# A change to a kernel

A Trainium2 kernel in raw Bass. Each change is traced through the code before it is run; then its result is given, and at the end why.

## The kernel

This version passes the check below. Lines that stand in the diff are not repeated here, as marked.

~~~python
import numpy as np
import concourse.bass as bass
from concourse import mybir
from contextlib import ExitStack
P = 128
TOKENS = 128
HALF = 512
def done(t):
    return t + 1
def at(i, n):
    return isinstance(i, int) and i == n
def wait(engine, sem, value):
    if isinstance(value, int) and value <= 0:
        return
    engine.wait_ge(sem, value)
class Piece:
    def __init__(self, shared, width, start, end):
        self.x = slice(start, end)
        lead = shared if start == 0 else 0
        self.own = slice(lead, lead + end - start)
        self.bank = slice(0, lead + end - start)
        self.w = slice(0 if start == 0 else shared + start, shared + end)
def cut(shared, width, edges):
    return [Piece(shared, width, a, b) for a, b in zip(edges, edges[1:])]
class Chain:
    def __init__(self, engine, sem, n):
        self.engine, self.sem, self.n, self.at = engine, sem, n, 0
    def begin(self, t):
        self.t, self.at = t, 0
    def link(self, instruction):
        self.at += 1
        assert self.at <= self.n
        instruction.then_inc(self.sem, 1)
        self.engine.wait_ge(self.sem, self.t * self.n + self.at)
def build(nc, x, W0, A0, Wr, B0, Wc, A2, B2, W3, bias3, A3, B3, lang_ids, ids, out):
    F32, F32R, I32, U32 = mybir.dt.float32, mybir.dt.float32r, mybir.dt.int32, mybir.dt.uint32
    ACT = mybir.ActivationFunctionType
    ALU = mybir.AluOpType
    TILES = x.shape[0]
    KB = W0.shape[1]
    D = W0.shape[2]
    RANK = B2.shape[3]
    EXPERTS = Wr.shape[2]
    ER = EXPERTS * RANK
    BT = TOKENS // Wc.shape[1]
    TB = Wc.shape[1]
    BR = BT * RANK
    BANDS = P // BR
    HL = ER + EXPERTS
    HALVES = D // HALF
    D3W = 2 * BR
    PIECES0 = cut(HL, D, (0, 256, 640, D))
    PIECES3 = cut(D3W, D, (0, 320, 672, D))
    KH = KB // HALVES
    LANG_BIAS, SCALE0, SCALE3 = 5.0, 2.0, 2.0
    STAGES = 4
    CH_W0, CH_B0, CH_W3, CHUNKS = 0, KB, KB + 1, 2 * KB + 1
    LANG, COND, AD2, AD3 = range(4)
    ctx = ExitStack()
    with ctx:
        def sb(name, shape, dt=F32):
            return ctx.enter_context(nc.sbuf_tensor(name, shape, dt))
        def pair(name, shape):
            return [sb(f"{name}_hi", shape, F32R), sb(f"{name}_lo", shape, F32R)]
        stage_ctx = ExitStack()
        stage = [stage_ctx.enter_context(nc.sbuf_tensor(f"stage{s}", [P, D], F32)) for s in range(STAGES)]
        stage_ctx.close()
        x3 = pair("x3", [P, KB, TOKENS])
        up3 = sb("up3", [P, D], F32R)
        outb = sb("outb", [P, D])
        w0 = pair("w0", [P, KB, HL + D])
        b0 = pair("b0", [P, D])
        w3 = [sb("w3_hi", [P, KB, D3W + D], F32R),
              sb("w3_lo", [P, KB, D], F32R)]
        d3 = w3[0][:, :, 0:D3W].rearrange("p k (c b r) -> p k c b r", c=2, b=BT)
# ... lines 76 to 87 stand in the diff
        ident = sb("ident", [P, P])
# ... lines 89 to 102 stand in the diff
        hgT = pair("hgT", [P, TOKENS])
        lg = sb("lg", [P, EXPERTS])
        top = sb("top", [P, 8])
        topi = sb("topi", [P, 8], U32)
        topf = sb("topf", [P, 2])
        gdiff = sb("gdiff", [P, 1])
        gexp = sb("gexp", [P, 1])
        gden = sb("gden", [P, 1])
        grec = sb("grec", [P, 1])
        gw = sb("gw", [P, 2])
        gsel = sb("gsel", [P, 2, EXPERTS])
        gates = sb("gates", [P, EXPERTS])
        def bank(name):
            return ctx.enter_context(nc.psum_tensor(name, [P, HALF], F32))
        ps_x1 = [bank(f"ps_x1_{n}") for n in range(len(PIECES0))]
        ps_x23 = [bank(f"ps_x23_{h}") for h in range(HALVES)]
        ps_out = [bank(f"ps_out_{n}") for n in range(len(PIECES3))]
        ps_hl, ps_d3 = ps_x1[0], ps_out[0]
        ps_h2, ps_h3T, ps_hgT = ps_x1[1], ps_x1[1], ps_out[1]
        hi, lo = 0, 1
        def sem(name):
            return ctx.enter_context(nc.semaphore(name))
        def sems(name, n=HALVES):
            return [sem(f"{name}{h}") for h in range(n)]
        ld_x, ld_mix, ld_d2, ld_up2, ld_d3, ld_up3 = map(sem, ("ld_x", "ld_mix", "ld_d2", "ld_up2", "ld_d3", "ld_up3"))
        ld_ids, ld_lang, ld_bias, ld_a0, ld_wr = map(sem, ("ld_ids", "ld_lang", "ld_bias", "ld_a0", "ld_wr"))
        ld_stage = [sem(f"ld_stage{s}") for s in range(STAGES)]
        st_out = sem("st_out")
# ... lines 131 to 147 stand in the diff
            with engine.Fori(2, TILES - 1) as i:
                step(i, True, True, True)
            step(TILES - 1, True, True, False)
            step(TILES, False, True, False)
        block = ctx.enter_context(nc.Block())
        @block.sync
        def _(sp):
            ids_at = ids_sb[:, :].rearrange("o (w t b) -> o w t b", w=3, b=BT)
            def load_x(t):
                wait(sp, dve_x, done(t - 1))
# ... lines 158 to 183 stand in the diff
                sp.dma_start(stage[n % STAGES][:, :], src).then_inc(ld_stage[n % STAGES], 16)
            load_x(0)
            sp.dma_start(upraw[:, :].rearrange("p (k e) -> p k e", k=KB), A0).then_inc(ld_a0, 16)
            sp.dma_start(wrraw[:, :, :], Wr).then_inc(ld_wr, 16)
            for n in range(STAGES):
                load_chunk(n)
            sp.dma_start(ids_sb[:, :], ids[None, :]).then_inc(ld_ids, 16)
            sp.dma_start(lang_sb[:, :], lang_ids[None, :].to_broadcast([P, TILES * BT])).then_inc(ld_lang, 16)
            for n in range(STAGES, CH_W3):
                load_chunk(n)
            load_x(1)
# ... lines 195 to 222 stand in the diff
                    load_down(i + 1, AD3, d3raw, A3, dve_d3, ld_d3)
                if back:
                    for made in dve_out:
                        wait(sp, made, done(i - 1))
                    sp.dma_start(out[i - 1], outb[:, :]).then_inc(st_out, 16)
            for i in (0, 1):
                step(i, True, i > 0, True)
            with sp.Fori(2, TILES - 2) as i:
                step(i, True, True, True)
            step(TILES - 2, True, True, True)
            step(TILES - 1, True, True, False)
            step(TILES, False, True, False)
            wait(sp, st_out, 16 * TILES)
        @block.gpsimd
        def _(pool):
            chain = Chain(pool, pool_const, CONSTS)
            chain.begin(0)
            chain.link(nc.gpsimd.memset(ident[:, :], 0.0))
            chain.link(nc.gpsimd.affine_select(out=ident[:, :], in_=ident[:, :], compare_op=ALU.not_equal, fill=1.0, base=0,
                                               pattern=[[-1, P]], channel_multiplier=1))
# ... lines 243 to 254 stand in the diff
                s = stage[n % STAGES]
                wait(pool, ld_stage[n % STAGES], 16 * (n // STAGES + 1))
                nc.gpsimd.tensor_tensor(out=s[:, own], in0=s[:, own], in1=ident[:, :], op=ALU.add).then_inc(pool_w, 1)
            def mix_identity(t):
                wait(pool, ld_mix, 16 * BT * done(t))
                wait(pool, pe_x2[1], done(t - 1))
                nc.gpsimd.tensor_tensor(out=mix[:, :], in0=mixraw[:, :], in1=ident[:, :], op=ALU.add).then_inc(pool_mix, 1)
            for k in range(KB):
                add_identity(CH_W0 + k)
            mix_identity(0)
            for k in range(STAGES):
                add_identity(CH_W3 + k)
            mix_identity(1)
            for k in range(STAGES, KB):
                add_identity(CH_W3 + k)
            with pool.Fori(2, TILES) as t:
                mix_identity(t)
        @block.scalar
        def _(act):
            def round_to(dst, src):
                return nc.scalar.activation(dst, src, ACT.Copy)
            def chunk_hi(n):
                if n == CH_B0:
                    wait(act, ld_stage[n % STAGES], 16 * (n // STAGES + 1))
                else:
                    wait(act, pool_w, n + 1 if n < CH_B0 else n)
                dst = w0[hi][:, n, HL:] if n < CH_B0 else b0[hi][:, :] if n == CH_B0 else w3[hi][:, n - CH_W3, D3W:]
                round_to(dst, stage[n % STAGES][:, :]).then_inc(act_w, 1)
            def x_hi(t):
# ... lines 284 to 303 stand in the diff
            wait(act, ld_wr, 16)
            round_to(w0[hi][:, :, ER:HL], wrraw[:, :, :]).then_inc(act_w0d, 1)
            for n in range(CH_W0, CH_W3):
                chunk_hi(n)
            def step(i, front, back, more):
# ... lines 309 to 327 stand in the diff
                        round_to(x3[hi][:, h * KH:(h + 1) * KH, :], ps_x23[h][:, :].rearrange("p (k t) -> p k t", k=KH)).then_inc(act_x3[h], 1)
# ... lines 329 to 357 stand in the diff
            def rest(dst, src, rounded):
                return nc.vector.tensor_tensor(out=dst, in0=src, in1=rounded.bitcast(F32), op=ALU.subtract)
            def chunk_lo(n):
                wait(dve, act_w, n + 1)
                src = stage[n % STAGES][:, :]
                if n < CH_B0:
                    i = rest(w0[lo][:, n, HL:], src, w0[hi][:, n, HL:])
                elif n == CH_B0:
                    i = rest(b0[lo][:, :], src, b0[hi][:, :])
                else:
                    i = rest(w3[lo][:, n - CH_W3, :], src, w3[hi][:, n - CH_W3, D3W:])
                i.then_inc(dve_w, 1)
# ... lines 370 to 389 stand in the diff
                chain.begin(t)
                chain.link(nc.vector.tensor_scalar(hpart[:, :], ps_d3[:, BR:2 * BR], SCALE3, None, ALU.mult))
                for b in range(BT):
# ... lines 393 to 401 stand in the diff
                chain.begin(t)
                chain.link(nc.vector.tensor_tensor(out=lg[:, :], in0=ps_hl[:, ER:HL], in1=rbias[:, t, :], op=ALU.add))
                meanwhile()
                chain.link(nc.vector.max(top[:, :], lg[:, :]))
                nc.vector.tensor_tensor(out=gdiff[:, :], in0=top[:, 1:2], in1=top[:, 0:1], op=ALU.subtract).then_inc(dve_diff, 1)
                chain.link(nc.vector.max_index(topi[:, :], top[:, :], lg[:, :]))
                chain.link(nc.vector.tensor_copy(topf[:, :], topi[:, 0:2]))
                wait(dve, act_exp, done(t))
                chain.link(nc.vector.tensor_scalar(gden[:, :], gexp[:, :], 1.0, None, ALU.add))
                chain.link(nc.vector.reciprocal(grec[:, :], gden[:, :]))
                chain.link(nc.vector.tensor_scalar(gw[:, 0:1], grec[:, :], SCALE0, None, ALU.mult))
                chain.link(nc.vector.tensor_scalar(gw[:, 1:2], gexp[:, :], gw[:, 0:1], None, ALU.mult))
                for j in range(2):
                    chain.link(nc.vector.tensor_scalar(gsel[:, j, :], iota_e[:, :], topf[:, j:j + 1], gw[:, j:j + 1],
                                                       ALU.is_equal, ALU.mult))
                chain.link(nc.vector.tensor_tensor(out=gates[:, :], in0=gsel[:, 0, :], in1=gsel[:, 1, :], op=ALU.add))
                nc.vector.tensor_tensor(out=hg[:, :, :], in0=ps_hl[:, 0:ER].rearrange("p (e r) -> p e r", r=RANK),
# ... lines 419 to 425 stand in the diff
            rest(w0[lo][:, :, 0:ER], upraw[:, :].rearrange("p (k e) -> p k e", k=KB), w0[hi][:, :, 0:ER])
            rest(w0[lo][:, :, ER:HL], wrraw[:, :, :], w0[hi][:, :, ER:HL]).then_inc(dve_w0d, 1)
            for n in range(CH_W0, CH_W0 + 2):
# ... lines 429 to 436 stand in the diff
                setup.link(nc.vector.tensor_copy(lang_f[rows, :], lang_at[rows, b, :]))
            setup.link(nc.vector.tensor_tensor(out=rbias[:, :, :], in0=lang_f[:, :, None].to_broadcast([P, TILES, EXPERTS]),
                                               in1=iota_e[:, None, :].to_broadcast([P, TILES, EXPERTS]), op=ALU.is_equal))
            setup.link(nc.vector.tensor_scalar(rbias[:, :, :], rbias[:, :, :], LANG_BIAS, None, ALU.mult))
            for n in range(CH_W0 + 2, CH_W3):
# ... lines 442 to 456 stand in the diff
                        own = slice(h * KH, (h + 1) * KH)
                        rest(x3[lo][:, own, :], ps_x23[h][:, :].rearrange("p (k t) -> p k t", k=KH), x3[hi][:, own, :]).then_inc(dve_x3[h], 1)
# ... lines 459 to 479 stand in the diff
                        nc.vector.tensor_tensor(out=outb[:, piece.x], in0=ps_out[n][:, piece.own], in1=bias_row[:, piece.x],
                                                op=ALU.add).then_inc(dve_out[n], 1)
            steps(dve, step)
        @block.tensor
        def _(pe):
            PASSES = ((hi, hi), (hi, lo), (lo, hi))
            def layer0(f, n, ks):
                piece = PIECES0[n]
                for k in ks:
                    for m, (a, c) in enumerate(PASSES):
                        last = nc.tensor.matmul(ps_x1[n][:, piece.bank], xT[a][:, k, :], w0[c][:, k, piece.w],
                                                start=k == 0 and m == 0, stop=k == KB - 1 and m == len(PASSES) - 1)
                return last
            def layer3(b, n):
                piece = PIECES3[n]
                wait(pe, dve_out[n], done(b - 1))
                for k in range(KB):
                    if at(b, 0) and n == 0:
                        wait(pe, dve_w, CH_W3 + k + 1)
                    for m, (a, c) in enumerate(PASSES):
                        bank, w = (piece.bank, piece.w) if c == hi else (piece.own, piece.x)
                        last = nc.tensor.matmul(ps_out[n][:, bank], x3[a][:, k, :], w3[c][:, k, w],
                                                start=k == 0 and m == 0, stop=k == KB - 1 and m == len(PASSES) - 1)
                return last
            wait(pe, pool_const, CONSTS)
            wait(pe, dve_w0d, 1)
            def step(i, front, back, more):
                f, b = i, 0 if at(i, 1) else i - 1
                if front:
                    wait(pe, dve_x, done(f))
                    wait(pe, act_x1[0], done(f - 1))
                    wait(pe, dve_hg, done(f - 1))
                if at(i, 0):
                    for k in range(KB):
                        wait(pe, dve_w, CH_W0 + k + 1)
                        for n in range(len(PIECES0)):
                            last = layer0(f, n, (k,))
                            if n == 0 and k == KB - 1:
                                last.then_inc(pe_hl, 1)
                    last.then_inc(pe_xT, 1)
                elif front:
                    layer0(f, 0, range(KB)).then_inc(pe_hl, 1)
                if back:
                    wait(pe, dve_h2T, done(b))
                    wait(pe, dve_up2, done(b))
                    for h in range(HALVES):
                        for k in range(KH):
                            last = nc.tensor.matmul(ps_x23[h][:, k * TOKENS:(k + 1) * TOKENS],
                                                    up2[:, (h * KH + k) * P:(h * KH + k + 1) * P], h2T[:, :],
                                                    start=False, stop=k == KH - 1, skip_group_check=True)
                        last.then_inc(pe_x3[h], 1)
                if front and back:
                    for n in (1, 2):
                        wait(pe, act_x1[n], done(f - 1))
                        layer0(f, n, range(KH) if n == 2 else range(KB))
                if front:
                    wait(pe, dve_hg, done(f))
                    wait(pe, dve_out[1], done(i - 2))
                    nc.tensor.transpose(ps_hgT[:, 0:TOKENS], hg[:, :, :].rearrange("p e r -> p (e r)"), ident[:, :]).then_inc(pe_hgT, 1)
                    if back:
                        layer0(f, 2, range(KH, KB)).then_inc(pe_xT, 1)
                    wait(pe, dve_hgT, done(f))
                    if at(f, 0):
                        wait(pe, dve_w, CH_B0 + 1)
                    for n, piece in enumerate(PIECES0):
                        for m, (a, c) in enumerate(PASSES):
                            last = nc.tensor.matmul(ps_x1[n][:, piece.own], hgT[a][:, :], b0[c][:, piece.x],
                                                    start=False, stop=m == len(PASSES) - 1, skip_group_check=True)
                        last.then_inc(pe_x1[n], 1)
                if back:
                    for h in range(HALVES):
                        wait(pe, dve_x3[h], done(b))
                    wait(pe, dve_d3, done(b))
                    layer3(b, 0).then_inc(pe_d3, 1)
                    layer3(b, 1)
                if front:
                    for n in range(len(PIECES0)):
# ... lines 557 to 570 stand in the diff
                    layer3(b, 2)
                    wait(pe, act_h3T, done(b))
                    wait(pe, dve_up3, done(b))
                    for n, piece in enumerate(PIECES3):
                        nc.tensor.matmul(ps_out[n][:, piece.own], h3T[:, :], up3[:, piece.x],
# ... lines 576 to 586 stand in the diff
           L1_cond_weights, L2_cond_A, L2_cond_B, L3_cond_W, L3_cond_b, L3_cond_lora_As, L3_cond_lora_Bs):
    import concourse.bacc as bacc
    from concourse.bass_utils import run_bass_kernel_spmd
    def a(v):
        return np.asarray(v)
    def contiguous(v):
        return np.ascontiguousarray(v)
    B, S, D = x.shape
    KB, TILES = D // P, B * S // TOKENS
    def by_block(m):
        m = a(m)
        m = m.reshape(m.shape[:-2] + (KB, P, m.shape[-1]))
        return contiguous(np.swapaxes(m, -3, -2))
    E, R, _ = L0_cond_A.shape
    arrays = {
        "x": by_block(np.swapaxes(a(x).reshape(TILES, TOKENS, D), 1, 2)),
        "w0": by_block(a(L0_cond_W).T),
        "a0": by_block(a(L0_cond_A).reshape(E * R, D).T),
        "wr": by_block(a(L0_cond_Wr).T),
        "b0": contiguous(a(L0_cond_B).transpose(0, 2, 1).reshape(E * R, D)),
        "wc": contiguous(a(L1_cond_weights)),
        "a2": contiguous(a(L2_cond_A).transpose(0, 2, 1)),
        "b2": by_block(a(L2_cond_B).transpose(0, 2, 1)),
        "w3": by_block(a(L3_cond_W).T),
        "bias3": contiguous(a(L3_cond_b)),
        "a3": by_block(a(L3_cond_lora_As)),
        "b3": contiguous(a(L3_cond_lora_Bs)),
        "lang_ids": contiguous(a(itok_B_0_7)),
        "ids": np.concatenate([a(itok_B_0_15), a(itok_B_4_50), a(itok_B_0_23)]),
    }
    nc = bacc.Bacc("TRN2", target_bir_lowering=False, num_devices=1)
    args = [nc.dram_tensor(n, v.shape, mybir.dt.from_np(v.dtype), kind="ExternalInput").ap() for n, v in arrays.items()]
    out = nc.dram_tensor("out", (TILES, TOKENS, D), mybir.dt.float32, kind="ExternalOutput").ap()
    build(nc, *args, out)
    r = run_bass_kernel_spmd(nc, [arrays], core_ids=[0])
    return r.results[0]["out"].reshape(B, S, D)
~~~

## The check

Each version is built for the chip and then run in the instruction-level simulator with its race detector on. The run must end, and the outputs must be finite and agree with the reference within bounds. A version can fail by a data race, a semaphore race, a deadlock, NaN or inf, wrong values, a read of memory that it has not written, or a refusal by the build. The simulator fills memory that was never written with NaN and refuses most reads of bytes that still belong to an earlier tile. The race detector takes semaphore waits and drains, with what follows from them, as order. Queue order serves between TensorE's matmuls and transposes, except in the row-tile case below; on another engine it does not order a compute instruction's write after an earlier compute instruction's read, whatever the distance. It also counts as data races, when nothing orders them, two engines on one PSUM bank and 32-partition quadrant, reads included; two matmuls from different row tiles of one tiling mode into one bank and quadrant; and two Pool instructions in which different Q7 cores both read or both write the same 16 partitions, the cores being counted from each operand's start partition. A wait on an engine's compute instruction covers its earlier compute instructions. Most reads of SBUF or PSUM bytes last written under another tensor's name are refused, padding included.

## Change 1, to the kernel above

~~~diff
--- before.py
+++ after.py
@@ -76,12 +76,15 @@
         bias_row = sb("bias_row", [P, D])
         xraw = sb("xraw", [P, KB, TOKENS])
         xT = pair("xT", [P, KB, TOKENS])
-        x12 = sb("x12", [P, D])
+        with nc.sbuf_tensor("x1", [P, D], F32) as x1:
+            pass
+        x2 = pair("x2", [P, D])
         upraw = sb("upraw", [P, D])
+        up2raw, up3raw = upraw[0:BR, :], upraw[BR:2 * BR, :]
         up2 = sb("up2", [P, D], F32R)
         d2raw = sb("d2raw", [P, BT, KB, RANK])
         d3raw = sb("d3raw", [P, BT, KB, RANK])
-        d2 = sb("d2", [P, KB, BT, BANDS, RANK])
+        d2 = sb("d2", [P, KB, 2, BT, RANK], F32R)
         mixraw = sb("mixraw", [P, P])
         mix = sb("mix", [P, P])
         wrraw = sb("wrraw", [P, KB, EXPERTS])
@@ -89,14 +92,13 @@
         ids_sb = sb("ids_sb", [1, 3 * TILES * BT], I32)
         lang_sb = sb("lang_sb", [P, TILES * BT], I32)
         lang_f = sb("lang_f", [P, TILES])
-        part_no = sb("part_no", [P, 1], I32)
-        h_sign = sb("h_sign", [P, 1])
-        band_sign = sb("band_sign", [P, 1])
+        own_batch = sb("own_batch", [BR, BT, TB])
         iota_e = sb("iota_e", [P, EXPERTS])
         rbias = sb("rbias", [P, TILES, EXPERTS])
         hpart = sb("hpart", [P, BR])
         hsum = sb("hsum", [P, BT, RANK])
-        hstack = sb("hstack", [P, BT, BANDS, RANK], F32R)
+        hstack = sb("hstack", [P, BANDS, BT, RANK], F32R)
+        h2 = sb("h2", [BR, TOKENS])
         h2T = sb("h2T", [P, TOKENS], F32R)
         h3T = sb("h3T", [P, TOKENS], F32R)
         hg = sb("hg", [P, EXPERTS, RANK])
@@ -131,17 +133,18 @@
         pe_hl, pe_xT, pe_hgT, pe_d2, pe_d3, pe_h3T = map(sem, ("pe_hl", "pe_xT", "pe_hgT", "pe_d2", "pe_d3", "pe_h3T"))
         pe_x2, pe_x3 = map(sems, ("pe_x2", "pe_x3"))
         pe_x1, pe_out = sems("pe_x1", len(PIECES0)), sems("pe_out", len(PIECES3))
-        act_w, act_w0d, act_x, act_exp, act_d2, act_up2, act_d3, act_up3, act_hgT, act_h2T, act_h3T = map(
-            sem, ("act_w", "act_w0d", "act_x", "act_exp", "act_d2", "act_up2", "act_d3", "act_up3", "act_hgT", "act_h2T", "act_h3T"))
+        act_w, act_w0d, act_x, act_exp, act_d2, act_up2, act_d3, act_up3, act_hgT, act_fold, act_h2T, act_h3T = map(
+            sem, ("act_w", "act_w0d", "act_x", "act_exp", "act_d2", "act_up2", "act_d3", "act_up3", "act_hgT", "act_fold", "act_h2T", "act_h3T"))
         act_x2, act_x3 = map(sems, ("act_x2", "act_x3"))
         act_x1 = sems("act_x1", len(PIECES0))
-        dve_w, dve_w0d, dve_x, dve_diff, dve_hg, dve_up2, dve_d3, dve_up3, dve_hgT, dve_h2T, dve_h3 = map(
-            sem, ("dve_w", "dve_w0d", "dve_x", "dve_diff", "dve_hg", "dve_up2", "dve_d3", "dve_up3", "dve_hgT", "dve_h2T", "dve_h3"))
-        dve_x3 = sems("dve_x3")
+        dve_w, dve_w0d, dve_x, dve_diff, dve_hg, dve_up2, dve_d3, dve_up3, dve_hgT, dve_d2, dve_own, dve_h2T, dve_h3 = map(
+            sem, ("dve_w", "dve_w0d", "dve_x", "dve_diff", "dve_hg", "dve_up2", "dve_d3", "dve_up3", "dve_hgT", "dve_d2", "dve_own", "dve_h2T", "dve_h3"))
+        dve_x2, dve_x3 = map(sems, ("dve_x2", "dve_x3"))
         dve_out = sems("dve_out", len(PIECES3))
         pool_const, pool_w, pool_mix = map(sem, ("pool_const", "pool_w", "pool_mix"))
-        ch_setup, ch_gate, ch_h3 = map(sem, ("ch_setup", "ch_gate", "ch_h3"))
-        CONSTS = 10
+        ch_setup, ch_gate, ch_h2, ch_h3 = map(sem, ("ch_setup", "ch_gate", "ch_h2", "ch_h3"))
+        EARLY = CH_W3 + 4
+        CONSTS = 8
         def steps(engine, step):
             for i in (0, 1):
                 step(i, True, i > 0, True)
@@ -158,26 +161,17 @@
                 sp.dma_start(xraw[:, :, :], x[t]).then_inc(ld_x, 16)
             def index(which, t, b, n):
                 return sp.value_load(ids_at[0:1, which - 1, t, b:b + 1], min_val=0, max_val=n - 1)
-            def load_mix(t):
-                wait(sp, pool_mix, done(t - 1))
-                for b in range(BT):
-                    own = slice(b * TB, (b + 1) * TB)
-                    sp.dma_start(mixraw[own, own], Wc[index(COND, t, b, Wc.shape[0])]).then_inc(ld_mix, 16)
-            def load_down(t, which, raw, table, free, arrived):
+            def load_chosen(t, which, table, into, free, arrived):
+                chosen = [index(which, t, b, table.shape[0]) for b in range(BT)]
                 wait(sp, free, done(t - 1))
                 for b in range(BT):
-                    sp.dma_start(raw[:, b, :, :], table[index(which, t, b, table.shape[0])]).then_inc(arrived, 16)
-            def load_up(t, which, table, arrived):
-                for b in range(BT):
-                    src = table[index(which, t, b, table.shape[0])]
-                    sp.dma_start(upraw[b * P // BT:(b + 1) * P // BT, :],
-                                 src[None, :, :].to_broadcast([BANDS, RANK, D])).then_inc(arrived, 16)
-            def load_up2(t):
-                wait(sp, dve_up3, done(t - 1))
-                load_up(t, AD2, A2, ld_up2)
-            def load_up3(t):
-                wait(sp, dve_up2, done(t))
-                load_up(t, AD3, B3, ld_up3)
+                    sp.dma_start(into(b), table[chosen[b]]).then_inc(arrived, 16)
+            def load_mix(t):
+                load_chosen(t, COND, Wc, lambda b: mixraw[b * TB:(b + 1) * TB, b * TB:(b + 1) * TB], pool_mix, ld_mix)
+            def load_down(t, which, raw, table, free, arrived):
+                load_chosen(t, which, table, lambda b: raw[:, b, :, :], free, arrived)
+            def load_up(t, which, raw, table, free, arrived):
+                load_chosen(t, which, table, lambda b: raw[b * RANK:(b + 1) * RANK, :], free, arrived)
             def load_chunk(n):
                 wait(sp, dve_w, n - STAGES + 1)
                 src = W0[:, n] if n < CH_B0 else B0 if n == CH_B0 else W3[:, n - CH_W3]
@@ -195,28 +189,24 @@
             wait(sp, ld_ids, 16)
             wait(sp, pool_const, CONSTS)
             load_mix(0)
-            load_down(0, AD2, d2raw, B2, act_d2, ld_d2)
+            load_down(0, AD2, d2raw, B2, dve_d2, ld_d2)
+            wait(sp, dve_w0d, 1)
+            load_up(0, AD2, up2raw, A2, dve_up2, ld_up2)
             load_down(0, AD3, d3raw, A3, dve_d3, ld_d3)
-            wait(sp, dve_w0d, 1)
-            load_up2(0)
             for n in range(CH_W3, CH_W3 + STAGES):
                 load_chunk(n)
+            sp.dma_start(bias_row[:, :], bias3[None, :].to_broadcast([P, D])).then_inc(ld_bias, 16)
             def step(i, front, back, more):
-                if front and not at(i, 0):
-                    load_up2(i)
+                if front:
+                    load_up(i, AD3, up3raw, B3, dve_up3, ld_up3)
                 if more:
                     load_mix(i + 1)
                 if at(i, 0):
-                    for n in range(CH_W3 + STAGES, CH_W3 + STAGES + 2):
+                    for n in range(CH_W3 + STAGES, CHUNKS):
                         load_chunk(n)
                 if more:
-                    load_down(i + 1, AD2, d2raw, B2, act_d2, ld_d2)
-                if front:
-                    load_up3(i)
-                if at(i, 0):
-                    for n in range(CH_W3 + STAGES + 2, CHUNKS):
-                        load_chunk(n)
-                    sp.dma_start(bias_row[:, :], bias3[None, :].to_broadcast([P, D])).then_inc(ld_bias, 16)
+                    load_down(i + 1, AD2, d2raw, B2, dve_d2, ld_d2)
+                    load_up(i + 1, AD2, up2raw, A2, dve_up2, ld_up2)
                 if more and not (isinstance(i, int) and i + 2 >= TILES):
                     load_x(i + 2)
                 if more:
@@ -243,12 +233,12 @@
             chain.link(nc.gpsimd.memset(mixraw[:, :], 0.0))
             chain.link(nc.gpsimd.iota(iota_e[:, :], pattern=[[1, EXPERTS]], base=0, channel_multiplier=0,
                                       allow_small_or_imprecise_dtypes=True))
-            chain.link(nc.gpsimd.memset(band_sign[:, :], 0.0))
-            for b in range(BT):
-                chain.link(nc.gpsimd.memset(band_sign[b * TB + TB // 2:(b + 1) * TB, :], -1.0))
             chain.link(nc.gpsimd.memset(hsum[:, :, :], 0.0))
-            chain.link(nc.gpsimd.memset(h2T[:, :].bitcast(F32), 0.0))
-            chain.link(nc.gpsimd.iota(part_no[:, :], pattern=[[0, 1]], base=0, channel_multiplier=1))
+            chain.link(nc.gpsimd.memset(own_batch[:, :, :], 1.0))
+            chain.link(nc.gpsimd.affine_select(out=own_batch[:, :, :], in_=own_batch[:, :, :], compare_op=ALU.is_ge, fill=0.0,
+                                               base=0, pattern=[[-RANK, BT], [0, TB]], channel_multiplier=1))
+            chain.link(nc.gpsimd.affine_select(out=own_batch[:, :, :], in_=own_batch[:, :, :], compare_op=ALU.is_ge, fill=0.0,
+                                               base=RANK - 1, pattern=[[RANK, BT], [0, TB]], channel_multiplier=-1))
             def add_identity(n):
                 k = n - CH_W0 if n < CH_B0 else n - CH_W3
                 own = slice(k * P, (k + 1) * P)
@@ -284,20 +274,19 @@
                 wait(act, ld_x, 16 * done(t))
                 wait(act, pe_xT, done(t - 1))
                 round_to(xT[hi][:, :, :], xraw[:, :, :]).then_inc(act_x, 1)
-            def down2(t):
-                wait(act, ld_d2, 16 * BT * done(t))
-                wait(act, pe_d2, done(t - 1))
-                for b in range(BT):
-                    last = round_to(d2[:, :, b, :, :], d2raw[:, b, :, None, :].to_broadcast([P, KB, BANDS, RANK]))
-                last.then_inc(act_d2, 1)
-            def down3_hi(t):
-                wait(act, ld_d3, 16 * BT * done(t))
-                wait(act, pe_d3, done(t - 1))
-                round_to(d3[:, :, hi, :, :].rearrange("p k b r -> p b k r"), d3raw[:, :, :, :]).then_inc(act_d3, 1)
-            def up_hi(t, arrived, free, dst, made):
+            def down_hi(t, arrived, free, dst, raw, made):
                 wait(act, arrived, 16 * BT * done(t))
                 wait(act, free, done(t - 1))
-                round_to(dst[:, :], upraw[:, :]).then_inc(made, 1)
+                round_to(dst[:, :, hi, :, :].rearrange("p k b r -> p b k r"), raw[:, :, :, :]).then_inc(made, 1)
+            def up_hi(t, arrived, free, dst, raw, made):
+                wait(act, arrived, 16 * BT * done(t))
+                wait(act, free, done(t - 1))
+                for band in (0, 1):
+                    last = round_to(dst[band * BR:(band + 1) * BR, :], raw)
+                last.then_inc(made, 1)
+            def exp_top(t):
+                wait(act, dve_diff, done(t))
+                nc.scalar.activation(gexp[:, :], gdiff[:, :], ACT.Exp).then_inc(act_exp, 1)
             x_hi(0)
             wait(act, ld_a0, 16)
             round_to(w0[hi][:, :, 0:ER], upraw[:, :].rearrange("p (k e) -> p k e", k=KB)).then_inc(act_w0d, 1)
@@ -309,19 +298,21 @@
                 f, b = i, i - 1
                 if back:
                     wait(act, pe_d2, done(b))
-                    for n in range(BT):
-                        own = slice(n * TB, (n + 1) * TB)
-                        last = round_to(h2T[own, own], ps_h2[own, own])
+                    round_to(h2[:, :], ps_h2[BR:2 * BR, 0:TOKENS]).then_inc(act_fold, 1)
+                    wait(act, dve_own, done(b))
+                    for band in (0, 2):
+                        last = round_to(h2T[band * BR:(band + 1) * BR, :], h2[:, :])
                     last.then_inc(act_h2T, 1)
-                    if at(i, 1):
-                        wait(act, dve_w, CHUNKS)
-                    up_hi(b, ld_up3, pe_out[-1], up3, act_up3)
-                if front:
-                    wait(act, dve_diff, done(f))
-                    nc.scalar.activation(gexp[:, :], gdiff[:, :], ACT.Exp).then_inc(act_exp, 1)
-                if at(i, 0):
-                    chunk_hi(CH_W3)
-                    chunk_hi(CH_W3 + 1)
+                if at(i, 1):
+                    chunk_hi(EARLY)
+                    exp_top(f)
+                    for n in range(EARLY + 1, CHUNKS):
+                        chunk_hi(n)
+                    wait(act, dve_w, CHUNKS)
+                if back:
+                    up_hi(b, ld_up3, pe_out[-1], up3, up3raw, act_up3)
+                if front and not at(i, 1):
+                    exp_top(f)
                 if back:
                     for h in range(HALVES):
                         wait(act, pe_x3[h], done(b))
@@ -329,29 +320,24 @@
                 if front:
                     wait(act, pe_hgT, done(f))
                     round_to(hgT[hi][:, :], ps_hgT[:, 0:TOKENS]).then_inc(act_hgT, 1)
-                    down2(f)
-                    up_hi(f, ld_up2, pe_x3[1], up2, act_up2)
-                if at(i, 0):
-                    chunk_hi(CH_W3 + 2)
-                    chunk_hi(CH_W3 + 3)
-                if front:
+                    down_hi(f, ld_d2, pe_d2, d2, d2raw, act_d2)
                     for n, piece in enumerate(PIECES0):
                         wait(act, pe_x1[n], done(f))
-                        round_to(x12[:, piece.x], ps_x1[n][:, piece.own]).then_inc(act_x1[n], 1)
+                        round_to(x1[:, piece.x], ps_x1[n][:, piece.own]).then_inc(act_x1[n], 1)
                 if more:
                     x_hi(i + 1)
-                if front:
-                    down3_hi(f)
                 if back:
                     wait(act, pe_h3T, done(b))
                     round_to(h3T[:, :], ps_h3T[:, 0:TOKENS]).then_inc(act_h3T, 1)
                 if front:
                     for h in range(HALVES):
                         wait(act, pe_x2[h], done(f))
-                        round_to(x12[:, h * HALF:(h + 1) * HALF], ps_x23[h][:, :]).then_inc(act_x2[h], 1)
+                        round_to(x2[hi][:, h * HALF:(h + 1) * HALF], ps_x23[h][:, :]).then_inc(act_x2[h], 1)
+                    up_hi(f, ld_up2, pe_x3[1], up2, up2raw, act_up2)
+                    down_hi(f, ld_d3, pe_d3, d3, d3raw, act_d3)
                 if at(i, 0):
-                    for k in range(4, KB):
-                        chunk_hi(CH_W3 + k)
+                    for n in range(CH_W3, EARLY):
+                        chunk_hi(n)
             steps(act, step)
         @block.vector
         def _(dve):
@@ -370,20 +356,25 @@
             def x_lo(t):
                 wait(dve, act_x, done(t))
                 rest(xT[lo][:, :, :], xraw[:, :, :], xT[hi][:, :, :]).then_inc(dve_x, 1)
-            def down3_lo(t):
-                wait(dve, act_d3, done(t))
-                rest(d3[:, :, lo, :, :].rearrange("p k b r -> p b k r"), d3raw[:, :, :, :],
-                     d3[:, :, hi, :, :].rearrange("p k b r -> p b k r")).then_inc(dve_d3, 1)
-            def up_lo(t, rounded, dst, made):
+            def down_lo(t, rounded, dst, raw, made):
                 wait(dve, rounded, done(t))
-                nc.vector.scalar_tensor_tensor(out=dst[:, :], in0=dst[:, :].bitcast(F32), scalar=band_sign[:, :], in1=upraw[:, :],
-                                               op0=ALU.mult, op1=ALU.add).then_inc(made, 1)
+                rest(dst[:, :, lo, :, :].rearrange("p k b r -> p b k r"), raw[:, :, :, :],
+                     dst[:, :, hi, :, :].rearrange("p k b r -> p b k r")).then_inc(made, 1)
+            def up_lo(t, rounded, dst, raw, beside, made):
+                wait(dve, rounded, done(t))
+                for band in (2, 3):
+                    last = rest(dst[band * BR:(band + 1) * BR, :], raw, dst[beside * BR:(beside + 1) * BR, :])
+                last.then_inc(made, 1)
+            def h2_sum(t, chain):
+                wait(dve, act_fold, done(t))
+                chain.begin(t)
+                chain.link(nc.vector.tensor_tensor(out=h2[:, :], in0=ps_h2[0:BR, 0:TOKENS], in1=h2[:, :], op=ALU.add))
+                nc.vector.tensor_tensor(out=h2[:, :], in0=h2[:, :], in1=own_batch[:, :, :].rearrange("p b t -> p (b t)"),
+                                        op=ALU.mult).then_inc(dve_own, 1)
             def h2_lo(t):
                 wait(dve, act_h2T, done(t))
-                for b in range(BT):
-                    own = slice(b * TB, (b + 1) * TB)
-                    last = nc.vector.scalar_tensor_tensor(out=h2T[own, own], in0=h2T[own, own].bitcast(F32), scalar=h_sign[own, :],
-                                                          in1=ps_h2[own, own], op0=ALU.mult, op1=ALU.add)
+                for band in (1, 3):
+                    last = rest(h2T[band * BR:(band + 1) * BR, :], h2[:, :], h2T[0:BR, :])
                 last.then_inc(dve_h2T, 1)
             def h3_stack(t, chain):
                 wait(dve, pe_d3, done(t))
@@ -393,9 +384,9 @@
                     rows, cols = slice(b * TB, (b + 1) * TB), slice(b * RANK, (b + 1) * RANK)
                     chain.link(nc.vector.scalar_tensor_tensor(out=hsum[rows, b, :], in0=ps_d3[rows, cols], scalar=SCALE3,
                                                               in1=hpart[rows, cols], op0=ALU.mult, op1=ALU.add))
-                whole = hsum[:, :, None, :].to_broadcast([P, BT, BANDS // 2, RANK])
-                chain.link(nc.vector.tensor_copy(hstack[:, :, 0::2, :], whole))
-                nc.vector.tensor_tensor(out=hstack[:, :, 1::2, :], in0=whole, in1=hstack[:, :, 0::2, :].bitcast(F32),
+                whole = hsum[:, None, :, :].to_broadcast([P, BANDS // 2, BT, RANK])
+                chain.link(nc.vector.tensor_copy(hstack[:, 0::2, :, :], whole))
+                nc.vector.tensor_tensor(out=hstack[:, 1::2, :, :], in0=whole, in1=hstack[:, 0::2, :, :].bitcast(F32),
                                         op=ALU.subtract).then_inc(dve_h3, 1)
             def gate(t, chain, meanwhile):
                 wait(dve, pe_hl, done(t))
@@ -419,7 +410,8 @@
                                         in1=gates[:, :, None].to_broadcast([P, EXPERTS, RANK]), op=ALU.mult).then_inc(dve_hg, 1)
             gate_chain = Chain(dve, ch_gate, 11)
             h3_chain = Chain(dve, ch_h3, 4)
-            setup = Chain(dve, ch_setup, 6)
+            h2_chain = Chain(dve, ch_h2, 1)
+            setup = Chain(dve, ch_setup, 4)
             setup.begin(0)
             x_lo(0)
             wait(dve, act_w0d, 2)
@@ -429,8 +421,6 @@
                 chunk_lo(n)
             wait(dve, ld_lang, 16)
             wait(dve, pool_const, CONSTS)
-            setup.link(nc.vector.tensor_scalar(part_no[:, :], part_no[:, :], RANK, None, ALU.bitwise_and))
-            setup.link(nc.vector.tensor_scalar(h_sign[:, :], part_no[:, :], -1.0 / RANK, None, ALU.mult))
             lang_at = lang_sb[:, :].rearrange("p (t b) -> p b t", b=BT)
             for b in range(BT):
                 rows = slice(b * TB, (b + 1) * TB)
@@ -442,15 +432,22 @@
                 chunk_lo(n)
             def step(i, front, back, more):
                 f, b = i, i - 1
-                if back:
+                def meanwhile():
+                    if at(i, 1):
+                        chunk_lo(EARLY)
+                    elif back:
+                        up_lo(b, act_up3, up3, up3raw, 1, dve_up3)
+                if back:
+                    h2_sum(b, h2_chain)
                     h2_lo(b)
                 if front:
-                    gate(f, gate_chain, lambda: up_lo(b, act_up3, up3, dve_up3) if back else None)
-                elif back:
-                    up_lo(b, act_up3, up3, dve_up3)
-                if at(i, 0):
-                    chunk_lo(CH_W3)
-                    chunk_lo(CH_W3 + 1)
+                    gate(f, gate_chain, meanwhile)
+                else:
+                    meanwhile()
+                if at(i, 1):
+                    for n in range(EARLY + 1, CHUNKS):
+                        chunk_lo(n)
+                    up_lo(b, act_up3, up3, up3raw, 1, dve_up3)
                 if back:
                     for h in range(HALVES):
                         wait(dve, act_x3[h], done(b))
@@ -459,21 +456,24 @@
                 if front:
                     wait(dve, act_hgT, done(f))
                     rest(hgT[lo][:, :], ps_hgT[:, 0:TOKENS], hgT[hi][:, :]).then_inc(dve_hgT, 1)
-                    up_lo(f, act_up2, up2, dve_up2)
-                if at(i, 0):
-                    chunk_lo(CH_W3 + 2)
-                    chunk_lo(CH_W3 + 3)
+                    down_lo(f, act_d2, d2, d2raw, dve_d2)
                 if back:
                     h3_stack(b, h3_chain)
                 if more:
                     x_lo(i + 1)
                 if front:
-                    down3_lo(f)
+                    for h in range(HALVES):
+                        wait(dve, act_x2[h], done(f))
+                        own = slice(h * HALF, (h + 1) * HALF)
+                        rest(x2[lo][:, own], ps_x23[h][:, :], x2[hi][:, own]).then_inc(dve_x2[h], 1)
+                    up_lo(f, act_up2, up2, up2raw, 0, dve_up2)
+                    down_lo(f, act_d3, d3, d3raw, dve_d3)
                 if at(i, 0):
-                    for k in range(4, KB):
-                        chunk_lo(CH_W3 + k)
-                    wait(dve, ld_bias, 16)
-                if back:
+                    for n in range(CH_W3, EARLY):
+                        chunk_lo(n)
+                if back:
+                    if at(b, 0):
+                        wait(dve, ld_bias, 16)
                     wait(dve, st_out, 16 * done(b - 1))
                     for n, piece in enumerate(PIECES3):
                         wait(dve, pe_out[n], done(b))
@@ -557,14 +557,14 @@
                         wait(pe, act_x1[n], done(f))
                 if back:
                     wait(pe, dve_h3, done(b))
-                    nc.tensor.transpose(ps_h3T[:, 0:TOKENS], hstack[:, :, :, :].rearrange("p b c r -> p (b c r)").bitcast(F32),
+                    nc.tensor.transpose(ps_h3T[:, 0:TOKENS], hstack[:, :, :, :].rearrange("p c b r -> p (c b r)").bitcast(F32),
                                         ident[:, :]).then_inc(pe_h3T, 1)
                 if front:
                     wait(pe, pool_mix, done(f))
                     for h in range(HALVES):
                         for k in range(KH):
                             last = nc.tensor.matmul(ps_x23[h][:, k * TOKENS:(k + 1) * TOKENS],
-                                                    x12[:, (h * KH + k) * P:(h * KH + k + 1) * P], mix[:, :],
+                                                    x1[:, (h * KH + k) * P:(h * KH + k + 1) * P], mix[:, :],
                                                     start=k == 0, stop=False, skip_group_check=True)
                         last.then_inc(pe_x2[h], 1)
                 if back:
@@ -576,11 +576,13 @@
                                          start=False, stop=True, skip_group_check=True).then_inc(pe_out[n], 1)
                 if front:
                     for h in range(HALVES):
-                        wait(pe, act_x2[h], done(f))
-                    wait(pe, act_d2, done(f))
+                        wait(pe, dve_x2[h], done(f))
+                    wait(pe, dve_d2, done(f))
                     for k in range(KB):
-                        last = nc.tensor.matmul(ps_h2[:, 0:TOKENS], d2[:, k, :, :, :].rearrange("p b c r -> p (b c r)"),
-                                                x12[:, k * TOKENS:(k + 1) * TOKENS], start=k == 0, stop=k == KB - 1)
+                        for a in (hi, lo):
+                            last = nc.tensor.matmul(ps_h2[0:D3W, 0:TOKENS], d2[:, k, :, :, :].rearrange("p c b r -> p (c b r)"),
+                                                    x2[a][:, k * TOKENS:(k + 1) * TOKENS],
+                                                    start=k == 0 and a == hi, stop=k == KB - 1 and a == lo)
                     last.then_inc(pe_d2, 1)
             steps(pe, step)
 def kernel(x, itok_B_0_7, itok_B_0_15, itok_B_4_50, itok_B_0_23, L0_cond_W, L0_cond_Wr, L0_cond_A, L0_cond_B,
~~~

### Trace

1. The hunks, in order.
   - SBUF: `x12` becomes `x1`, opened and closed at once, then the pair `x2`. `upraw` gets views `up2raw` and `up3raw`. `d2` becomes F32R [P, KB, 2, BT, RANK]. `own_batch` and `h2` appear; `part_no`, `h_sign` and `band_sign` go. `hstack` puts bands first.
   - Semaphores: `act_fold`, `dve_d2`, `dve_own`, `dve_x2`, `ch_h2`; `EARLY`; `CONSTS` 10 to 8.
   - SP: `load_chosen`, split up loads, new chunk order, earlier bias load.
   - Pool: constants.
   - ACT: `down_hi`, `up_hi`, `exp_top`, fold, chunks 13 on in step 1, `x2[hi]`.
   - DVE: `down_lo`, `up_lo`, `h2_sum`, `h2_lo`, `meanwhile`, `x2[lo]`, setup chain 4.
   - PE: `hstack` order, `x1` in mix, d2 matmuls over both halves of `x2`.

2. Shapes. The old Pool chain had 8+BT links for `CONSTS = 10`, so BT=2 and TB=64. Four bands and 128 partitions give RANK=16, BR=32. D=1024 with KB=8 gives CH_W3=9, CHUNKS=17, EARLY=13. The new Pool links are two for `ident`, then `mixraw`, `iota_e`, `hsum`, and three for `own_batch`: 8, as the constant says. Setup has BT+2=4 links. h3 has 1+2+1=4.

3. Space is near the limit, so bytes per partition, with ER=128 and 8 experts. x3, up3, outb 16384; w0 74240; b0 8192; w3 34816+32768; bias_row, xraw 8192; xT 8192; x2 8192; upraw, up2 8192; the raw downs 2048; d2 2048; mix pair 1024; wrraw 256; ident 512: 205056. own_batch, h2, h2T, h3T, hg, hstack 3072, hgT 1024, hpart, hsum 256, iota 32, gate scraps about 384: 209824. Tables by tile add about 68 bytes times TILES. The Trainium skill gives about 208 KiB, so up to about 44 tiles fit. TILES is not printed; this is a leftover risk, and no overflow is shown.

4. Does `x2_hi` lie on `x1`? The immediate close puts it on the same bytes, so each tile alternates names. ACT writes `x1` for f after `pe_x1[n]` done(f), which PE signals after the d2 matmuls of f-1. PE had waited `dve_x2[h]` there, so the DVE reads of `x2[hi]` are covered too. ACT writes `x2[hi]` half h after `pe_x2[h]`, whose matmuls read exactly that half of `x1`. Mix waits `act_x1[n]` for all pieces, and these rewrite all 1024 columns under the right name. At f=0 there is no earlier user.

5. Is `x2[lo]` ordered? DVE waits `act_x2[h]`, which follows `pe_x2[h]` of f, which follows the d2 matmuls of f-1. Its PSUM read of `ps_x23[h]` comes after ACT's read, and PE touches that bank again only in x3, after `dve_h2T`. No bank meeting.

6. `h2` and its bank. PE writes `ps_h2[0:64]` in `ps_x1[1]`: rows 0–31 from the high downs, 32–63 from the low, each times high and low x2. ACT waits `pe_d2` and copies rows 32–63 to `h2`; DVE waits `act_fold`, adds rows 0–31, and masks after `ch_h2`. ACT waits `dve_own`, writes bands 0 and 2 of `h2T`; DVE then writes 1 and 3. Does PE overwrite the bank early? In the next step it writes only `ps_x1[0]` before `wait(pe, dve_h2T, done(b))`; `layer0(f, 1, ...)` follows that. ACT's next fold write to `h2` follows `pe_d2`, which comes after `dve_h2T`, so its own earlier reads are ordered by semaphores and not by queue order. All 128 rows of `h2T` are written, which replaces the removed memset.

7. Mask: `p-16b >= 0` and `15-p+16b >= 0` keep b = p//16 with p in 0..31, matching column order (b r). The kept token range is batch b's 64. DVE had waited `pool_const`.

8. Band values. `h2T` and `h3T` run high, low, high, low; up2 and up3 run high, high, low, low. The four products are complete. Rows inside a band are b*16+r in `load_up`, in `d2` and in `hstack`. Operand quadrants in `up_lo`: up2 takes raw at 0 with band 0; up3 takes raw at 32 with band 1. Both inputs start in one quadrant. F32R operands are all written by ACT or DVE as F32R.

9. `upraw` sharing. A0 fills all of it; `wait(sp, dve_w0d, 1)` precedes both up loads. Later `dve_up2` and `dve_up3` guard separate row ranges, each with 32 increments per tile against `16 * BT * done(t)`. The next DMAs are issued only after the consumer passed its wait, so no count is met early.

10. Chunks and deadlock.
    - Chunks 9–12 load against dve_w 6..9, all reached before step 0.
    - SP in step 0 loads 13..16 against dve_w 10..13, reached by `range(CH_W3, EARLY)` at the end of ACT and DVE step 0. Those tails need x(1), mix(0), up2 and the downs of tile 0, all issued earlier.
    - Pool does `mix_identity(1)` before chunk 13; it needs `pe_x2[1]` at 1 and load_mix(1), which SP issues before chunk 13.
    - Step 1: DVE runs `h2_sum`, so ACT passes `dve_own` and reaches `chunk_hi(13)`. DVE's `chunk_lo(13)` waits act_w 14, then gives `dve_diff`; ACT gives `act_exp`, does 14..16, and DVE does 14..16 after the gate. ACT then sees dve_w 17. No cycle.

11. Stage overlay: x3_hi, x3_lo, up3, outb lie on stages 0–3. ACT's first writes to `up3` and `x3[hi]` follow `wait(act, dve_w, CHUNKS)`; DVE's follow its own chunks through `act_up3` and `act_x3`. Pool and DMA use is behind `act_w` and `dve_w`.

12. Middle trip i: ACT's `up_hi(b)` needs ld_up3(b), issued first in SP step b, and pe_out(b-1), from PE step b. It precedes `exp_top`, while DVE runs `up_lo` before `dve_diff`; consistent. SP's `load_up(i, AD3)` waits dve_up3(i-1), made in DVE step i. `load_up(i+1, AD2)` waits dve_up2(i), which needs only loads from earlier steps. Last step: `meanwhile()` runs `up_lo`, and `h2_sum` uses tile TILES-1. In step 0 `meanwhile` does nothing.

13. Downs and bias. `d2` is rewritten by ACT after pe_d2(t-1), by DVE after `act_d2`; raw is reloaded after `dve_d2`. `d3` follows `pe_d3` likewise. `at(b, 0)` holds at i=1, so `ld_bias` is waited before the first `bias_row` read.

14. The forecast is a pass. The riskiest new access is ACT's write to `x1` over `x2_hi`, closed by `wait(act, pe_x1[n], done(f))` together with PE's earlier `wait(pe, dve_x2[h], ...)`. What remains is the unprinted tile count in the space sum.

Verdict before the run: it passes the check (chance of passing: 87 in 100).

### Result

The version passed the check.

## Why change 1 passed

A near version deadlocked:

~~~text
DeadlockException: Deadlock detected!
simulate(): machine quiescent with 52 timeline(s) still parked — deadlock:
  core 0 I-1054: parked on SemWait { wait: SyncWait { sync_type: semaphore, id: 151, ant_name: Some("dve_w"), wait_mode: sem_ge_imm, wait_value: Some(17), wait_reg: None }, receive_overhead_ns: 4 }
  core 0 I-1309: parked on SemWait { wait: SyncWait { sync_type: semaphore, id: 135, ant_name: Some("act_exp"), wait_mode: sem_ge_imm, wait_value: Some(2), wait_reg: None }, receive_overhead_ns: 7 }
[cut]
~~~

From that version to this one (the hunks that bear on the fault; one other is left out):

~~~diff
--- before.py
+++ after.py
@@ -287,4 +285,7 @@
                     last = round_to(dst[band * BR:(band + 1) * BR, :], raw)
                 last.then_inc(made, 1)
+            def exp_top(t):
+                wait(act, dve_diff, done(t))
+                nc.scalar.activation(gexp[:, :], gdiff[:, :], ACT.Exp).then_inc(act_exp, 1)
             x_hi(0)
             wait(act, ld_a0, 16)
@@ -304,12 +305,13 @@
                     last.then_inc(act_h2T, 1)
                 if at(i, 1):
-                    for n in range(EARLY, CHUNKS):
+                    chunk_hi(EARLY)
+                    exp_top(f)
+                    for n in range(EARLY + 1, CHUNKS):
                         chunk_hi(n)
                     wait(act, dve_w, CHUNKS)
                 if back:
                     up_hi(b, ld_up3, pe_out[-1], up3, up3raw, act_up3)
-                if front:
-                    wait(act, dve_diff, done(f))
-                    nc.scalar.activation(gexp[:, :], gdiff[:, :], ACT.Exp).then_inc(act_exp, 1)
+                if front and not at(i, 1):
+                    exp_top(f)
                 if back:
                     for h in range(HALVES):
~~~

The easiest place to break is step 1, where ACT and DVE hand the last weight chunks and the gate back and forth. DVE's `gate` runs `meanwhile()`, which is `chunk_lo(EARLY)`, chunk 13, then raises `dve_diff` and stops at `wait(dve, act_exp, done(t))`, value 2. Its loop over chunks 14 to 16 comes only after the gate. In this version ACT runs `chunk_hi(EARLY)`, which lets chunk 13 pass on DVE, and then `exp_top(f)`. Only after that come chunks 14 to 16 and `wait(act, dve_w, CHUNKS)`.

The near version ran all of `range(EARLY, CHUNKS)` and `wait(act, dve_w, CHUNKS)` before the exp. ACT then needed `dve_w` 17, DVE had reached only 14, and DVE needed `act_exp` 2 from an exp queued behind that wait. The message shows both ends: I-1054 parked on `dve_w` 17 and I-1309 on `act_exp` 2. The message names no engine, but in the code only DVE waits on `act_exp`. Besides ACT only PE waits for `dve_w` 17, and in step 1 PE parks earlier, at `wait(pe, dve_hg, done(f))`.

The deciding rule comes from the code with the Trainium skill's overview: each engine has its own instruction stream and meets the others only through semaphores, so a wait ahead of the increment its partner needs closes a cycle when what it waits for comes only behind the partner's own wait for that increment. The `dve_w` wait must stay ahead of `up_hi`, because `up3` lies on the stage bytes.

The trace in hindsight. The forecast was right. Step 10 decided it: it walks chunk 13, `dve_diff`, `act_exp` and chunks 14 to 16 in the order that the near version lacked, and ends with `dve_w` at 17. The space total recounts to 209824 bytes plus 68 per tile, against about 208 KiB, if each small gate tensor is taken as at least 32 bytes; their bare sizes sum to 224, not 384. TILES is not printed, so step 3 left that open; the pass settles that the build found room for this input. It rested also on inferred sizes such as 8 experts. Step 4's closure of `x1` over `x2_hi` agrees with the race detector's silence. Behaviour on a chip is not run.

To carry over. When one-time work is moved into a step where two engines already exchange results, list each engine's waits and increments in queue order for that step, and check that no wait for the partner's whole batch stands before the increment on which the partner stops midway.
